# A change to a kernel

A Trainium2 kernel in raw Bass. Each change is traced through the code before it is run; then its result is given, and at the end why.

## The reference

~~~python
import numpy as np
import jax
import jax.numpy as jnp
def _softmax(x, axis=-1):
    return jax.nn.softmax(x, axis=axis)
def _gelu(x):
    return jax.nn.gelu(x, approximate=True)
def _silu(x):
    return jax.nn.silu(x)
def _sigmoid(x):
    return jax.nn.sigmoid(x)
def _layernorm(x, axis=-1, eps=1e-05):
    m = jnp.mean(x, axis=axis, keepdims=True)
    v = jnp.var(x, axis=axis, keepdims=True)
    return (x - m) / jnp.sqrt(v + eps)
def _scatter_add(tgt, idx, src, axis=0):
    return tgt.at[idx].add(src)
def _segment_sum(src, seg, n):
    return jax.ops.segment_sum(src, seg, n)
kernel_name = 'mk_adj_preln_d1_adj_r2_4ea8b2'
def setup_inputs(seed: int=0):
    np.random.seed(seed)
    _w = jnp.asarray
    def _rec_inputs():
        import jax
        import jax.numpy as jnp
        _gk = jax.random.key(seed)
        x = -0.0002928 + 1 * jax.random.normal(jax.random.fold_in(_gk, 1), (8192, 128), jnp.float32)
        _w = (1.0 + jnp.arange(8192, dtype=jnp.float32)) ** (-0.5)
        _w = _w / _w.mean()
        _pij = jnp.clip(0.000488281 * _w[:, None] * _w[None, :], 0.0, 1.0)
        _a = jax.random.uniform(jax.random.fold_in(_gk, 2), (8192, 8192)) < _pij
        _a = jnp.logical_or(_a, jnp.eye(8192, dtype=bool))
        _af = _a.astype(jnp.float32)
        _af = _af * jax.random.uniform(jax.random.fold_in(_gk, 3), (8192, 8192), jnp.float32, 0.05, 1)
        adj = _af
        return (x, adj)
    x, adj = _rec_inputs()
    def _L0_gnn_setup():
        import jax, jax.numpy as jnp
        import numpy as np
        N, D_IN, D_OUT = (8192, 128, 128)
        key = jax.random.key(seed)
        k1, k2, k3, k4 = jax.random.split(key, 4)
        x = jax.random.normal(k1, (N, D_IN), dtype=jnp.float32)
        adj = jax.random.uniform(k2, (N, N), dtype=jnp.float32)
        W = jax.random.normal(k3, (D_IN, D_OUT), dtype=jnp.float32) / np.sqrt(D_IN)
        b = jax.random.normal(k4, (D_OUT,), dtype=jnp.float32) * 0.01
        return {'x': x, 'adj': adj, 'W': W, 'b': b}
    _L0_gnn_all = _L0_gnn_setup()
    _L0_gnn_in = {k: v for k, v in _L0_gnn_all.items() if k in ('W', 'b')}
    del _L0_gnn_all
    return {'x': x, 'adj': adj, 'L0_gnn_W': _L0_gnn_in['W'], 'L0_gnn_b': _L0_gnn_in['b']}
def reference(x, adj, L0_gnn_W, L0_gnn_b):
    import jax
    import jax.numpy as jnp
    def _L0_gnn_ref(x, adj, W, b):
        import jax, jax.numpy as jnp
        import numpy as np
        N, D_IN, D_OUT = (8192, 128, 128)
        support = jnp.matmul(x, W)
        out = jnp.matmul(adj, support) + b
        return jax.nn.relu(out)
    h = jnp.maximum(_layernorm(x, axis=-1), 0.0)
    x = x + _L0_gnn_ref(h, adj, L0_gnn_W, L0_gnn_b)
    return x
_drawn_inputs = setup_inputs
def setup_inputs(seed=0):
    import zlib
    import numpy as np
    out = dict(_drawn_inputs(seed))
    spreads = {}
    factors = {'L0_gnn_b': 8.0}
    for name, (base, spread) in spreads.items():
        noise = np.random.default_rng([zlib.crc32(name.encode()), seed]).standard_normal(out[name].shape)
        drawn = base * np.exp(spread * noise) if base else spread * noise
        out[name] = jnp.asarray(drawn.astype(out[name].dtype))
    for name, factor in factors.items():
        out[name] = (out[name] * factor).astype(out[name].dtype)
    return out
~~~

## The kernel

This version passes the check below. Lines that stand in the diff are not repeated here, as marked.

~~~python
# ... lines 1 to 3 stand in the diff
P = 128
BANK = 512
N = 8192
TILES = N // P
COL_BLOCKS = N // BANK
PSUM_BANKS = 8
WIDTHS = [6, 2, 6, 2]
DEPTHS = [1, 3, 1, 3]
FIRST_BLOCK = [0, 6, 8, 14]
FIRST_BANK = [0, 6, 0, 6]
STEPS = [-(-TILES // d) for d in DEPTHS]
FIRST_STEP = [sum(STEPS[:g]) for g in range(len(WIDTHS))]
ALL_STEPS = sum(STEPS)
# ... lines 17 to 24 stand in the diff
PROJECT_AFTER, RELU_AFTER, STORE_AFTER = 1, 4, 9
OUT_SLOTS = 2
EPS = 1e-5
ALU = mybir.AluOpType
ACT = mybir.ActivationFunctionType
AXIS = mybir.AxisListType
F32 = mybir.dt.float32
F32R = mybir.dt.float32r
def group_of(t):
    return max(g for g in range(len(WIDTHS)) if FIRST_STEP[g] <= t)
# ... lines 35 to 40 stand in the diff
    for g in range(len(WIDTHS) - 1):
        for c in range(WIDTHS[g]):
            if FIRST_STEP[g + 1] + DRAIN_AT[c] + after == t:
                return FIRST_BLOCK[g] + c
    return None
# ... lines 46 to 52 stand in the diff
        def sem(name):
            return ctx.enter_context(nc.semaphore(name))
        raw = sb("raw", [P, RAW_SLOTS, WIDEST])
        high = sb("high", [P, HIGH_SLOTS, WIDEST], F32R)
        low = sb("low", [P, LOW_SLOTS, WIDEST], F32R)
        h_high = sb("h_high", [P, TILES, P], F32R)
        h_low = sb("h_low", [P, TILES, P], F32R)
        x_sb = sb("x_sb", [P, X_SLOTS, BANK])
        z_sb = sb("z_sb", [P, Z_SLOTS, BANK])
        squares = sb("squares", [P, 4, P])
        neg_sum = sb("neg_sum", [P, TILES])
        neg_mean = sb("neg_mean", [P, TILES])
        sum_squares = sb("sum_squares", [P, TILES])
# ... lines 66 to 71 stand in the diff
        bias = sb("bias", [P, 1])
        sum_high = sb("sum_high", [P, OUT_SLOTS, BANK], F32R)
# ... lines 74 to 87 stand in the diff
        var_ready = sem("var_ready")
        rstd_ready = sem("rstd_ready")
        z_ready = sem("z_ready")
        h_high_ready = sem("h_high_ready")
# ... lines 92 to 101 stand in the diff
        products_done = sem("products_done")
        closing_products = sem("closing_products")
        sum_high_ready = sem("sum_high_ready")
        sum_low_ready = sem("sum_low_ready")
        projected = sem("projected")
        relu_ready = sem("relu_ready")
        output_ready = sem("output_ready")
        stored = [sem(f"stored{s}") for s in range(X_SLOTS)]
        block = ctx.enter_context(nc.Block())
# ... lines 111 to 169 stand in the diff
                n = drained_at(t, STORE_AFTER)
                if n is not None:
                    store(n)
            for t in range(ALL_STEPS, ALL_STEPS + STORE_AFTER):
                n = drained_at(t, STORE_AFTER)
                if n is not None:
                    store(n)
            for n in range(FIRST_BLOCK[-1], COL_BLOCKS):
                load_residual(n)
            for n in range(FIRST_BLOCK[-1], COL_BLOCKS):
                store(n)
            for s in range(X_SLOTS):
                sp.wait_ge(stored[s], 16 * (COL_BLOCKS // X_SLOTS))
        @block.gpsimd
        def _(pool):
            nc.gpsimd.memset(minus_half[:, :], -0.5).then_inc(constants_ready, 1)
            pool.wait_ge(constants_ready, 1)
            for j, (first, end) in enumerate(BATCHES):
# ... lines 188 to 196 stand in the diff
                                            x_sb[:, x_slot(j), cols],
                                            neg_mean[:, t:t + 1], rstd[:, t:t + 1],
                                            ALU.add, ALU.mult).then_inc(z_ready, 1)
# ... lines 200 to 226 stand in the diff
                nc.scalar.activation(sum_high[:, n % OUT_SLOTS, :], banks[:, bank_of(n), :],
                                     ACT.Copy).then_inc(sum_high_ready, 1)
            def relu(n):
                act.wait_ge(projected, n + 1)
                if n >= OUT_SLOTS:
# ... lines 232 to 275 stand in the diff
                    sum_to_high(n)
                n = drained_at(t, RELU_AFTER)
                if n is not None:
                    relu(n)
            for c in range(WIDTHS[-1]):
                act.wait_ge(closing_products, c + 1)
                sum_to_high(FIRST_BLOCK[-1] + c)
            for c in range(WIDTHS[-1]):
                relu(FIRST_BLOCK[-1] + c)
        @block.vector
# ... lines 286 to 324 stand in the diff
                                        sum_high[:, n % OUT_SLOTS, :].bitcast(F32),
                                        ALU.subtract).then_inc(sum_low_ready, 1)
            def add_x(n):
                dve.wait_ge(relu_ready, n + 1)
# ... lines 329 to 377 stand in the diff
                n = drained_at(t, RELU_AFTER)
                if n is not None:
                    add_x(n)
            for c in range(WIDTHS[-1]):
                sum_to_low(FIRST_BLOCK[-1] + c)
            for c in range(WIDTHS[-1]):
                add_x(FIRST_BLOCK[-1] + c)
        @block.tensor
        def _(pe):
            def product(t, c, k, h, tile, slot, start=False, stop=False):
                g = group_of(t)
                at = (c * depth_of(t) + k) * BANK
# ... lines 390 to 401 stand in the diff
                if n == 0:
                    pe.wait_ge(W_low_ready, 1)
                pe.wait_ge(sum_low_ready, n + 1)
                nc.tensor.matmul(out, W_high[:, :], sum_high[:, slot, :], start=True, stop=False)
# ... lines 406 to 446 stand in the diff
                    project(n)
# ... lines 448 to 458 stand in the diff
            for c in range(WIDTHS[g]):
                project(FIRST_BLOCK[g] + c)
def kernel(x, adj, L0_gnn_W, L0_gnn_b):
    import numpy as np
    import concourse.bacc as bacc
# ... lines 464 to 486 stand in the diff
~~~

## The check

Each version is built for the chip and then run in the instruction-level simulator with its race detector on. The run must end, and the outputs must be finite and agree with the reference within bounds. A version can fail by a data race, a semaphore race, a deadlock, NaN or inf, wrong values, a read of memory that it has not written, or a refusal by the build. The simulator fills memory that was never written with NaN and refuses most reads of bytes that still belong to an earlier tile.

## Change 1, to the kernel above

~~~diff
--- before.py
+++ after.py
@@ -1,3 +1,4 @@
+import itertools
 from contextlib import ExitStack
 import concourse.bass as bass
 from concourse import mybir
@@ -17,8 +18,9 @@
 LAST = ALL_STEPS - 1
 RAW_SLOTS, HIGH_SLOTS, LOW_SLOTS = 4, 3, 2
 WIDEST = max(w * d for w, d in zip(WIDTHS, DEPTHS)) * BANK
-OPENING = [1, 1, 2, 2]
 BATCHES = [(0, 1), (1, 4)] + [(t, t + 4) for t in range(4, TILES, 4)]
+EARLY = 4
+WARMING = 8
 X_SLOTS = 4
 Z_SLOTS = 2
 DRAIN_AT = [3, 6, 8, 11, 13, 16]
@@ -35,6 +37,46 @@
 def depth_of(t):
     g = group_of(t)
     return min(DEPTHS[g], TILES - (t - FIRST_STEP[g]) * DEPTHS[g])
+def split_of(t):
+    if t == 0:
+        return [1, 1, 2, 2]
+    if t < 6:
+        return [2, 2, 2]
+    if t < 32:
+        return [3, 3]
+    g = group_of(t)
+    return [1] * WIDTHS[g] if t == LAST else [WIDTHS[g]]
+def blocks_of(t, i):
+    start = sum(split_of(t)[:i])
+    return range(start, start + split_of(t)[i])
+def columns_of(t, i):
+    blocks = blocks_of(t, i)
+    deep = depth_of(t) * BANK
+    return slice(blocks[0] * deep, (blocks[-1] + 1) * deep)
+HALVED_BEFORE = [0, 0]
+def halved(t, i=None):
+    while len(HALVED_BEFORE) <= t:
+        HALVED_BEFORE.append(HALVED_BEFORE[-1] + len(split_of(len(HALVED_BEFORE) - 1)))
+    return HALVED_BEFORE[t] + (len(split_of(t)) if i is None else i + 1)
+def landed(t, i):
+    return 16 * len([s for s in range(t % RAW_SLOTS, t + 1, RAW_SLOTS) if i < len(split_of(s))])
+def squares_at(t):
+    if t in (2, 3):
+        return 3, range(8 + (t - 2) * 2, 10 + (t - 2) * 2)
+    j = t // 4 + 3
+    if t >= 4 and t % 4 in (1, 2) and j < len(BATCHES):
+        at = BATCHES[j][0] + (t % 4 - 1) * 2
+        return j, range(at, at + 2)
+    return None
+def mean_at(t):
+    j = 3 if t == 1 else t // 4 + 3 if t >= 4 and t % 4 == 0 else None
+    return j if j is not None and j < len(BATCHES) else None
+def variance_at(t):
+    j = 3 if t == 3 else t // 4 + 3 if t >= 4 and t % 4 == 2 else None
+    return j if j is not None and j < len(BATCHES) else None
+def rectified_at(t):
+    j = t // 4 + 2 if t % 4 == 2 else None
+    return j if j is not None and j < len(BATCHES) else None
 def x_slot(j):
     return max(j - 1, 0) % X_SLOTS
 def drained_at(t, after):
@@ -46,7 +88,7 @@
 def bank_of(n):
     g = max(g for g in range(len(WIDTHS)) if FIRST_BLOCK[g] <= n)
     return FIRST_BANK[g] + n - FIRST_BLOCK[g]
-def gnn_layer(nc, x_rows, x_blocks, adj_groups, W, b, out_blocks):
+def gnn_layer(nc, x_batches, x_blocks, adj_piece, W, b, out_blocks):
     with ExitStack() as ctx:
         def sb(name, shape, dt=F32):
             return ctx.enter_context(nc.sbuf_tensor(name, shape, dt))
@@ -66,6 +108,10 @@
         var_eps = sb("var_eps", [P, TILES])
         minus_half = sb("minus_half", [P, TILES])
         rstd = sb("rstd", [P, TILES])
+        warm = sb("warm", [P, P])
+        h_first = sb("h_first", [P, P])
+        stats = sb("stats", [P, 5, 6])
+        moments = sb("moments", [P, 5, 2])
         W_sb = sb("W_sb", [P, P])
         W_high = sb("W_high", [P, P], F32R)
         W_low = sb("W_low", [P, P], F32R)
@@ -74,14 +120,20 @@
         sum_low = sb("sum_low", [P, OUT_SLOTS, BANK], F32R)
         relu_out = sb("relu_out", [P, OUT_SLOTS, BANK])
         banks = ctx.enter_context(nc.psum_tensor("banks", [P, PSUM_BANKS, BANK], F32))
-        raw_landed = [sem(f"raw_landed{s}") for s in range(RAW_SLOTS)]
-        opening_landed = [sem(f"opening_landed{i}") for i in range(len(OPENING))]
-        closing_landed = [sem(f"closing_landed{c}") for c in range(WIDTHS[-1])]
+        raw_landed = [[sem(f"raw_landed{s}_{i}") for i in range(4 if s == 0 else 3)] for s in range(RAW_SLOTS)]
         x_landed = [sem(f"x_landed{s}") for s in range(X_SLOTS)]
         x_first_landed = sem("x_first_landed")
         res_landed = [sem(f"res_landed{s}") for s in range(X_SLOTS)]
         params_landed = sem("params_landed")
         constants_ready = sem("constants_ready")
+        warm_ready = sem("warm_ready")
+        stats_ready = sem("stats_ready")
+        moments_ready = sem("moments_ready")
+        centre_ready = sem("centre_ready")
+        centred = sem("centred")
+        h_first_ready = sem("h_first_ready")
+        early_high = sem("early_high")
+        early_low = sem("early_low")
         summed = sem("summed")
         mean_ready = sem("mean_ready")
         squared = sem("squared")
@@ -92,10 +144,6 @@
         h_low_ready = sem("h_low_ready")
         W_high_ready = sem("W_high_ready")
         W_low_ready = sem("W_low_ready")
-        opening_high = sem("opening_high")
-        opening_low = sem("opening_low")
-        closing_high = sem("closing_high")
-        closing_low = sem("closing_low")
         high_ready = sem("high_ready")
         low_ready = sem("low_ready")
         high_used = sem("high_used")
@@ -111,59 +159,45 @@
         def columns(t):
             g = group_of(t)
             return WIDTHS[g] * depth_of(t) * BANK
-        def landed(t):
-            return 16 * len([s for s in range(1, t + 1) if s % RAW_SLOTS == t % RAW_SLOTS])
         def x_landed_count(j):
             return 16 * len([i for i in range(1, j + 1) if x_slot(i) == x_slot(j)])
         @block.sync
         def _(sp):
             def load_x(j):
-                if j > X_SLOTS:
-                    sp.wait_ge(z_ready, BATCHES[j - X_SLOTS][1])
-                first, end = BATCHES[j]
-                at = first % 4
-                into = x_sb[:, x_slot(j), at * P:(at + end - first) * P]
-                sp.dma_start(into, x_rows[:, first * P:end * P]) \
-                  .then_inc(x_first_landed if j == 0 else x_landed[x_slot(j)], 16)
+                if j == 5:
+                    sp.wait_ge(centred, EARLY)
+                    sp.wait_ge(squared, BATCHES[1][1] - BATCHES[1][0])
+                if j > 5:
+                    sp.wait_ge(z_ready, BATCHES[j - X_SLOTS][1] - EARLY)
+                sp.dma_start(x_sb[:, x_slot(j), :], x_batches[j]).then_inc(x_landed[x_slot(j)], 16)
+            def load_piece(t, i):
+                sp.dma_start(raw[:, t % RAW_SLOTS, columns_of(t, i)], adj_piece(t, i)) \
+                  .then_inc(raw_landed[t % RAW_SLOTS][i], 16)
             def load_residual(n):
                 if n < X_SLOTS:
-                    sp.wait_ge(z_ready, TILES)
+                    sp.wait_ge(z_ready, TILES - EARLY)
                 else:
                     sp.wait_ge(stored[n % X_SLOTS], 16 * (n // X_SLOTS))
                 sp.dma_start(x_sb[:, n % X_SLOTS, :], x_blocks[n]).then_inc(res_landed[n % X_SLOTS], 16)
             def store(n):
                 sp.wait_ge(output_ready, n + 1)
                 sp.dma_start(out_blocks[n], x_sb[:, n % X_SLOTS, :]).then_inc(stored[n % X_SLOTS], 16)
-            load_x(0)
-            start = 0
-            for i, width in enumerate(OPENING):
-                cols = slice(start * BANK, (start + width) * BANK)
-                sp.dma_start(raw[:, 0, cols], adj_groups[0][0][:, cols]).then_inc(opening_landed[i], 16)
-                start += width
-                if i == 0:
-                    load_x(1)
-                if i == 1:
-                    load_x(2)
-                if i == 2:
-                    load_x(3)
-            sp.dma_start(W_sb[:, :], W).then_inc(params_landed, 16)
-            sp.dma_start(bias[:, :], b).then_inc(params_landed, 16)
+            for i in range(len(split_of(0))):
+                load_piece(0, i)
             for t in range(1, ALL_STEPS):
-                g = group_of(t)
-                s = t - FIRST_STEP[g]
-                if g == 0 and s % 4 == 1 and s // 4 + 4 < len(BATCHES):
-                    load_x(s // 4 + 4)
-                if t >= RAW_SLOTS:
-                    sp.wait_ge(low_ready, t - RAW_SLOTS + 1)
-                if t == LAST:
-                    half = columns(t) // WIDTHS[g]
-                    for c in range(WIDTHS[g]):
-                        cols = slice(c * half, (c + 1) * half)
-                        sp.dma_start(raw[:, t % RAW_SLOTS, cols], adj_groups[g][s][:, cols]) \
-                          .then_inc(closing_landed[c], 16)
-                else:
-                    sp.dma_start(raw[:, t % RAW_SLOTS, 0:columns(t)], adj_groups[g][s]) \
-                      .then_inc(raw_landed[t % RAW_SLOTS], 16)
+                if t in (2, 3):
+                    load_x(t + 1)
+                if t >= 4 and t % 4 == 1 and t // 4 + 4 < len(BATCHES):
+                    load_x(t // 4 + 4)
+                if t == RAW_SLOTS:
+                    sp.wait_ge(products_done, 1)
+                if t > RAW_SLOTS:
+                    sp.wait_ge(low_ready, halved(t - RAW_SLOTS))
+                for i in range(len(split_of(t))):
+                    load_piece(t, i)
+                if t == 7:
+                    sp.dma_start(W_sb[:, :], W).then_inc(params_landed, 16)
+                    sp.dma_start(bias[:, :], b).then_inc(params_landed, 16)
                 n = drained_at(t, 0)
                 if n is not None:
                     load_residual(n)
@@ -188,9 +222,15 @@
                 pool.wait_ge(var_ready, j + 1)
                 nc.gpsimd.tensor_tensor(rstd[:, first:end], var_eps[:, first:end],
                                         minus_half[:, first:end], ALU.pow).then_inc(rstd_ready, 1)
+                if j < 2:
+                    continue
                 pool.wait_ge(rstd_ready, j + 1)
-                if j >= 3:
-                    pool.wait_ge(h_low_ready, BATCHES[j - Z_SLOTS][1])
+                if j == 2:
+                    pool.wait_ge(centre_ready, 2)
+                if j == 3:
+                    pool.wait_ge(early_low, EARLY - 1)
+                if j > 3:
+                    pool.wait_ge(h_low_ready, BATCHES[j - Z_SLOTS][1] - EARLY)
                 for t in range(first, end):
                     cols = slice(t % 4 * P, t % 4 * P + P)
                     nc.gpsimd.tensor_scalar(z_sb[:, x_slot(j) % Z_SLOTS, cols],
@@ -200,27 +240,21 @@
         @block.scalar
         def _(act):
             def square(j, tiles):
-                act.wait_ge(mean_ready, j + 1)
+                act.wait_ge(mean_ready, 1 if j == 1 else j - 1)
                 for t in tiles:
                     cols = slice(t % 4 * P, t % 4 * P + P)
-                    if t >= 4:
-                        act.wait_ge(squared, t - 3)
-                    nc.scalar.activation(squares[:, t % 4, :], x_sb[:, x_slot(j), cols], ACT.Square,
+                    before = t - 1 if j == 1 else t - 5
+                    if before >= 4:
+                        act.wait_ge(squared, before - 3)
+                    nc.scalar.activation(squares[:, before % 4, :], x_sb[:, x_slot(j), cols], ACT.Square,
                                          bias=neg_mean[:, t:t + 1],
                                          accum_out=sum_squares[:, t:t + 1]).then_inc(squared, 1)
             def rectify(j):
                 first, end = BATCHES[j]
-                act.wait_ge(z_ready, end)
-                at = first % 4
+                act.wait_ge(z_ready, end - EARLY)
                 nc.scalar.activation(h_high[:, first:end, :],
-                                     z_sb[:, x_slot(j) % Z_SLOTS, at * P:(at + end - first) * P]
-                                     .rearrange("p (t d) -> p t d", d=P),
+                                     z_sb[:, x_slot(j) % Z_SLOTS, :].rearrange("p (t d) -> p t d", d=P),
                                      ACT.Relu).then_inc(h_high_ready, 1)
-            def opening(i):
-                start = sum(OPENING[:i])
-                cols = slice(start * BANK, (start + OPENING[i]) * BANK)
-                act.wait_ge(opening_landed[i], 16)
-                nc.scalar.activation(high[:, 0, cols], raw[:, 0, cols], ACT.Copy).then_inc(opening_high, 1)
             def sum_to_high(n):
                 if n >= OUT_SLOTS:
                     act.wait_ge(projected, n - OUT_SLOTS + 1)
@@ -232,44 +266,26 @@
                     act.wait_ge(output_ready, n - OUT_SLOTS + 1)
                 nc.scalar.activation(relu_out[:, n % OUT_SLOTS, :], banks[:, bank_of(n), :], ACT.Relu,
                                      bias=bias[:, 0:1]).then_inc(relu_ready, 1)
-            square(0, range(0, 1))
-            opening(0)
-            rectify(0)
-            opening(1)
+            act.dma_start(x_sb[:, 0, 0:P], x_batches[0]).then_inc(x_first_landed, 16)
+            act.dma_start(x_sb[:, 0, P:BANK], x_batches[1]).then_inc(x_landed[0], 16)
+            act.dma_start(x_sb[:, 1, :], x_batches[2]).then_inc(x_landed[1], 16)
             square(1, range(1, 4))
-            opening(2)
-            rectify(1)
-            opening(3)
-            act.wait_ge(params_landed, 32)
-            nc.scalar.activation(W_high[:, :], W_sb[:, :], ACT.Copy).then_inc(W_high_ready, 1)
-            square(2, range(4, 8))
             for t in range(1, ALL_STEPS):
-                g = group_of(t)
-                s = t - FIRST_STEP[g]
-                if t >= HIGH_SLOTS:
-                    act.wait_ge(low_ready, t - HIGH_SLOTS + 1)
-                    act.wait_ge(high_used, t - HIGH_SLOTS + 1)
-                if t == LAST:
-                    half = columns(t) // WIDTHS[g]
-                    for c in range(WIDTHS[g]):
-                        cols = slice(c * half, (c + 1) * half)
-                        act.wait_ge(closing_landed[c], 16)
-                        nc.scalar.activation(high[:, t % HIGH_SLOTS, cols], raw[:, t % RAW_SLOTS, cols],
-                                             ACT.Copy).then_inc(closing_high, 1)
-                else:
-                    act.wait_ge(raw_landed[t % RAW_SLOTS], landed(t))
-                    nc.scalar.activation(high[:, t % HIGH_SLOTS, 0:columns(t)],
-                                         raw[:, t % RAW_SLOTS, 0:columns(t)],
+                if t > HIGH_SLOTS:
+                    act.wait_ge(low_ready, halved(t - HIGH_SLOTS))
+                    act.wait_ge(high_used, t - HIGH_SLOTS)
+                for i in range(len(split_of(t))):
+                    cols = columns_of(t, i)
+                    act.wait_ge(raw_landed[t % RAW_SLOTS][i], landed(t, i))
+                    nc.scalar.activation(high[:, t % HIGH_SLOTS, cols], raw[:, t % RAW_SLOTS, cols],
                                          ACT.Copy).then_inc(high_ready, 1)
-                if g == 0:
-                    j = t // 4 + 3
-                    if t % 4 == 1 and j < len(BATCHES):
-                        square(j, range(BATCHES[j][0], BATCHES[j][0] + 2))
-                    if t % 4 == 2:
-                        if j < len(BATCHES):
-                            square(j, range(BATCHES[j][0] + 2, BATCHES[j][1]))
-                        if j - 1 < len(BATCHES):
-                            rectify(j - 1)
+                if squares_at(t) is not None:
+                    square(*squares_at(t))
+                if rectified_at(t) is not None:
+                    rectify(rectified_at(t))
+                if t == 9:
+                    act.wait_ge(params_landed, 32)
+                    nc.scalar.activation(W_high[:, :], W_sb[:, :], ACT.Copy).then_inc(W_high_ready, 1)
                 n = drained_at(t, 0)
                 if n is not None:
                     act.wait_ge(products_done, FIRST_STEP[group_of(t)])
@@ -286,39 +302,52 @@
         def _(dve):
             def mean(j):
                 first, end = BATCHES[j]
+                order = 1 if j == 1 else j - 1
                 at = first % 4
-                if j == 0:
-                    dve.wait_ge(x_first_landed, 16)
-                else:
-                    dve.wait_ge(x_landed[x_slot(j)], x_landed_count(j))
+                dve.wait_ge(x_landed[x_slot(j)], x_landed_count(j))
                 nc.vector.tensor_reduce(neg_sum[:, first:end],
                                         x_sb[:, x_slot(j), at * P:(at + end - first) * P]
                                         .rearrange("p (t d) -> p t d", d=P),
                                         AXIS.X, ALU.add, negate=True).then_inc(summed, 1)
-                dve.wait_ge(summed, j + 1)
+                dve.wait_ge(summed, order)
                 nc.vector.tensor_scalar(neg_mean[:, first:end], neg_sum[:, first:end], 1.0 / P, None,
                                         ALU.mult).then_inc(mean_ready, 1)
             def variance(j):
                 first, end = BATCHES[j]
-                dve.wait_ge(squared, end)
+                dve.wait_ge(squared, end - 1 if j == 1 else end - 5)
                 nc.vector.tensor_scalar(var_eps[:, first:end], sum_squares[:, first:end], 1.0 / P, EPS,
                                         ALU.mult, ALU.add).then_inc(var_ready, 1)
+            def statistics(at, t, j):
+                cols = slice(t % 4 * P, t % 4 * P + P)
+                nc.vector.bn_stats(stats[:, at, :], x_sb[:, x_slot(j), cols]).then_inc(stats_ready, 1)
+            def aggregate(at):
+                nc.vector.bn_aggr(moments[:, at, :], stats[:, at, :]).then_inc(moments_ready, 1)
+            def var_and_mean(at, first, end):
+                here = slice(at, at + end - first)
+                nc.vector.tensor_scalar(var_eps[:, first:end], moments[:, here, 1], EPS, None,
+                                        ALU.add).then_inc(var_ready, 1)
+                nc.vector.tensor_scalar(neg_mean[:, first:end], moments[:, here, 0], -1.0, None,
+                                        ALU.mult).then_inc(centre_ready, 1)
+            def centre(t):
+                cols = slice(t % 4 * P, t % 4 * P + P)
+                nc.vector.tensor_scalar(z_sb[:, 0, cols], x_sb[:, 0, cols], neg_mean[:, t:t + 1], 0.0,
+                                        ALU.add, ALU.max).then_inc(centred, 1)
+            def early_halves(t):
+                cols = slice(t % 4 * P, t % 4 * P + P)
+                nc.vector.tensor_scalar(h_high[:, t, :], z_sb[:, 0, cols], rstd[:, t:t + 1], None,
+                                        ALU.mult).then_inc(early_high, 1)
+                dve.wait_ge(early_high, t)
+                nc.vector.scalar_tensor_tensor(h_low[:, t, :], z_sb[:, 0, cols], rstd[:, t:t + 1],
+                                               h_high[:, t, :].bitcast(F32),
+                                               ALU.mult, ALU.subtract).then_inc(early_low, 1)
             def rectified_low(j):
                 first, end = BATCHES[j]
-                at = first % 4
-                dve.wait_ge(h_high_ready, j + 1)
+                dve.wait_ge(h_high_ready, j - 1)
                 nc.vector.scalar_tensor_tensor(h_low[:, first:end, :],
-                                               z_sb[:, x_slot(j) % Z_SLOTS, at * P:(at + end - first) * P]
+                                               z_sb[:, x_slot(j) % Z_SLOTS, :]
                                                .rearrange("p (t d) -> p t d", d=P),
                                                0.0, h_high[:, first:end, :].bitcast(F32),
                                                ALU.max, ALU.subtract).then_inc(h_low_ready, end - first)
-            def opening(i):
-                start = sum(OPENING[:i])
-                cols = slice(start * BANK, (start + OPENING[i]) * BANK)
-                dve.wait_ge(opening_high, i + 1)
-                last = nc.vector.tensor_tensor(low[:, 0, cols], raw[:, 0, cols],
-                                               high[:, 0, cols].bitcast(F32), ALU.subtract)
-                last.then_inc(opening_low if i < len(OPENING) - 1 else low_ready, 1)
             def sum_to_low(n):
                 dve.wait_ge(sum_high_ready, n + 1)
                 nc.vector.tensor_tensor(sum_low[:, n % OUT_SLOTS, :], banks[:, bank_of(n), :],
@@ -329,49 +358,62 @@
                 dve.wait_ge(res_landed[n % X_SLOTS], 16 * (n // X_SLOTS + 1))
                 nc.vector.tensor_tensor(x_sb[:, n % X_SLOTS, :], x_sb[:, n % X_SLOTS, :],
                                         relu_out[:, n % OUT_SLOTS, :], ALU.add).then_inc(output_ready, 1)
-            mean(0)
-            variance(0)
-            rectified_low(0)
-            opening(0)
+            nc.vector.memset(warm[:, :], 0.0).then_inc(warm_ready, 1)
+            dve.wait_ge(x_first_landed, 16)
+            statistics(0, 0, 0)
+            dve.wait_ge(stats_ready, 1)
+            aggregate(0)
+            dve.wait_ge(moments_ready, 1)
+            var_and_mean(0, 0, 1)
+            dve.wait_ge(centre_ready, 1)
+            centre(0)
+            dve.wait_ge(centred, 1)
+            dve.wait_ge(rstd_ready, 1)
+            nc.vector.tensor_scalar(h_first[:, :], z_sb[:, 0, 0:P], rstd[:, 0:1], None,
+                                    ALU.mult).then_inc(h_first_ready, 1)
             mean(1)
-            opening(1)
+            dve.wait_ge(mean_ready, 1)
+            for t in range(1, 4):
+                centre(t)
+            dve.wait_ge(x_landed[1], 16)
+            for t in range(4, 8):
+                statistics(t - 3, t, 2)
             variance(1)
-            mean(2)
-            opening(2)
-            rectified_low(1)
-            opening(3)
-            variance(2)
-            mean(3)
-            dve.wait_ge(W_high_ready, 1)
-            nc.vector.tensor_tensor(W_low[:, :], W_sb[:, :], W_high[:, :].bitcast(F32),
-                                    ALU.subtract).then_inc(W_low_ready, 1)
+            dve.wait_ge(stats_ready, 5)
+            for t in range(4, 8):
+                aggregate(t - 3)
+            dve.wait_ge(moments_ready, 5)
+            var_and_mean(1, 4, 8)
+            dve.wait_ge(centred, EARLY)
+            dve.wait_ge(rstd_ready, 2)
+            for t in range(1, 4):
+                early_halves(t)
             for t in range(1, ALL_STEPS):
-                g = group_of(t)
                 if t >= LOW_SLOTS:
                     dve.wait_ge(products_done, t - LOW_SLOTS + 1)
-                if t == LAST:
-                    half = columns(t) // WIDTHS[g]
-                    for c in range(WIDTHS[g]):
-                        cols = slice(c * half, (c + 1) * half)
-                        dve.wait_ge(closing_high, c + 1)
-                        nc.vector.tensor_tensor(low[:, t % LOW_SLOTS, cols], raw[:, t % RAW_SLOTS, cols],
-                                                high[:, t % HIGH_SLOTS, cols].bitcast(F32),
-                                                ALU.subtract).then_inc(closing_low, 1)
-                else:
-                    dve.wait_ge(high_ready, t)
-                    nc.vector.tensor_tensor(low[:, t % LOW_SLOTS, 0:columns(t)],
-                                            raw[:, t % RAW_SLOTS, 0:columns(t)],
-                                            high[:, t % HIGH_SLOTS, 0:columns(t)].bitcast(F32),
+                for i in range(len(split_of(t))):
+                    cols = columns_of(t, i)
+                    dve.wait_ge(high_ready, halved(t, i))
+                    nc.vector.tensor_tensor(low[:, t % LOW_SLOTS, cols], raw[:, t % RAW_SLOTS, cols],
+                                            high[:, t % HIGH_SLOTS, cols].bitcast(F32),
                                             ALU.subtract).then_inc(low_ready, 1)
-                if g == 0:
-                    j = t // 4 + 3
-                    if t % 4 == 0 and j < len(BATCHES):
-                        mean(j)
-                    if t % 4 == 2:
-                        if j < len(BATCHES):
-                            variance(j)
-                        if j - 1 < len(BATCHES):
-                            rectified_low(j - 1)
+                if mean_at(t) is not None:
+                    mean(mean_at(t))
+                if variance_at(t) is not None:
+                    variance(variance_at(t))
+                if rectified_at(t) is not None:
+                    rectified_low(rectified_at(t))
+                if t == 9:
+                    dve.wait_ge(h_first_ready, 1)
+                    nc.vector.tensor_scalar(h_high[:, 0, :], h_first[:, :], 1.0, None,
+                                            ALU.mult).then_inc(early_high, 1)
+                    dve.wait_ge(early_high, EARLY)
+                    nc.vector.tensor_tensor(h_low[:, 0, :], h_first[:, :], h_high[:, 0, :].bitcast(F32),
+                                            ALU.subtract).then_inc(early_low, 1)
+                if t == 13:
+                    dve.wait_ge(W_high_ready, 1)
+                    nc.vector.tensor_tensor(W_low[:, :], W_sb[:, :], W_high[:, :].bitcast(F32),
+                                            ALU.subtract).then_inc(W_low_ready, 1)
                 n = drained_at(t, 0)
                 if n is not None:
                     sum_to_low(n)
@@ -390,12 +432,18 @@
                 return nc.tensor.matmul(banks[:, FIRST_BANK[g] + c, :],
                                         h[:, (t - FIRST_STEP[g]) * DEPTHS[g] + k, :],
                                         tile[:, slot, at:at + BANK], start=start, stop=stop)
-            def h_is_there(t, sem_of, counts_tiles):
-                if group_of(t) > 0:
-                    return
-                j = max(j for j in range(len(BATCHES)) if BATCHES[j][0] <= t)
-                if t == BATCHES[j][0]:
-                    pe.wait_ge(sem_of, BATCHES[j][1] if counts_tiles else j + 1)
+            def high_is_there(t):
+                if t < EARLY:
+                    pe.wait_ge(early_high, t)
+                elif t < TILES and t % 4 == 0:
+                    pe.wait_ge(h_high_ready, t // 4)
+            def low_is_there(t):
+                if t < EARLY:
+                    pe.wait_ge(early_low, t)
+                elif t < TILES and t % 4 == 0:
+                    pe.wait_ge(h_low_ready, t)
+                elif t == TILES:
+                    pe.wait_ge(early_low, EARLY)
             def project(n):
                 slot = n % OUT_SLOTS
                 out = banks[:, bank_of(n), :]
@@ -406,41 +454,43 @@
                 nc.tensor.matmul(out, W_low[:, :], sum_high[:, slot, :], start=False, stop=False)
                 nc.tensor.matmul(out, W_high[:, :], sum_low[:, slot, :], start=False, stop=True) \
                   .then_inc(projected, 1)
-            h_is_there(0, h_high_ready, False)
-            for i in range(len(OPENING)):
-                pe.wait_ge(opening_high, i + 1)
-                if i == 0:
-                    pe.wait_ge(h_low_ready, 1)
-                for c in range(sum(OPENING[:i]), sum(OPENING[:i + 1])):
-                    product(0, c, 0, h_high, high, 0, start=True)
-                    last = product(0, c, 0, h_low, high, 0)
-            last.then_inc(high_used, 1)
-            for i in range(len(OPENING)):
-                if i < len(OPENING) - 1:
-                    pe.wait_ge(opening_low, i + 1)
-                else:
-                    pe.wait_ge(low_ready, 1)
-                for c in range(sum(OPENING[:i]), sum(OPENING[:i + 1])):
-                    last = product(0, c, 0, h_high, low, 0)
+            pe.wait_ge(warm_ready, 1)
+            for _ in range(WARMING):
+                nc.tensor.matmul(banks[:, PSUM_BANKS - 1, 0:P], warm[:, :], warm[:, :], start=True, stop=True)
+            pe.wait_ge(h_first_ready, 1)
+            for i in range(len(split_of(0))):
+                pe.wait_ge(raw_landed[0][i], 16)
+                for c in blocks_of(0, i):
+                    last = nc.tensor.matmul(banks[:, FIRST_BANK[0] + c, :], h_first[:, :],
+                                            raw[:, 0, c * BANK:(c + 1) * BANK], start=True, stop=False)
             last.then_inc(products_done, 1)
             for t in range(1, LAST):
                 g = group_of(t)
                 s = t - FIRST_STEP[g]
-                order = [(c, k) for k in range(depth_of(t)) for c in range(WIDTHS[g])]
                 opens, closes = s == 0, s == STEPS[g] - 1
-                pe.wait_ge(high_ready, t)
-                h_is_there(t, h_high_ready, False)
+                depths = range(depth_of(t))
+                pieces = range(len(split_of(t)))
                 if opens and g >= 2:
                     pe.wait_ge(relu_ready, FIRST_BLOCK[g - 1])
-                for c, k in order:
-                    product(t, c, k, h_high, high, t % HIGH_SLOTS, start=opens and k == 0)
-                h_is_there(t, h_low_ready, True)
-                for c, k in order:
-                    last = product(t, c, k, h_low, high, t % HIGH_SLOTS)
+                for i in pieces:
+                    pe.wait_ge(high_ready, halved(t, i))
+                    if i == 0:
+                        high_is_there(t)
+                    for k in depths:
+                        for c in blocks_of(t, i):
+                            product(t, c, k, h_high, high, t % HIGH_SLOTS, start=opens and k == 0)
+                    if i == 0:
+                        low_is_there(t)
+                    for k in depths:
+                        for c in blocks_of(t, i):
+                            last = product(t, c, k, h_low, high, t % HIGH_SLOTS)
                 last.then_inc(high_used, 1)
-                pe.wait_ge(low_ready, t + 1)
-                for c, k in order:
-                    last = product(t, c, k, h_high, low, t % LOW_SLOTS, stop=closes and k == depth_of(t) - 1)
+                for i in pieces:
+                    pe.wait_ge(low_ready, halved(t, i))
+                    for k in depths:
+                        for c in blocks_of(t, i):
+                            last = product(t, c, k, h_high, low, t % LOW_SLOTS,
+                                           stop=closes and k == depth_of(t) - 1)
                 last.then_inc(products_done, 1)
                 n = drained_at(t, PROJECT_AFTER)
                 if n is not None:
@@ -448,11 +498,11 @@
             t = LAST
             g = group_of(t)
             for c in range(WIDTHS[g]):
-                pe.wait_ge(closing_high, c + 1)
+                pe.wait_ge(high_ready, halved(t, c))
                 for k in range(depth_of(t)):
                     product(t, c, k, h_high, high, t % HIGH_SLOTS)
                     product(t, c, k, h_low, high, t % HIGH_SLOTS)
-                pe.wait_ge(closing_low, c + 1)
+                pe.wait_ge(low_ready, halved(t, c))
                 for k in range(depth_of(t)):
                     last = product(t, c, k, h_high, low, t % LOW_SLOTS, stop=k == depth_of(t) - 1)
                 last.then_inc(closing_products, 1)
@@ -464,23 +514,32 @@
     from concourse.bass_utils import run_bass_kernel_spmd
     nc = bacc.Bacc("TRN2", target_bir_lowering=False, num_devices=1)
     x, adj = np.asarray(x), np.asarray(adj)
+    tiles = x.reshape(TILES, P, P).transpose(1, 0, 2)
     arrays = {
-        "x_rows": np.ascontiguousarray(x.reshape(TILES, P, P).transpose(1, 0, 2)).reshape(P, TILES * P),
         "x_blocks": np.ascontiguousarray(x.T.reshape(P, COL_BLOCKS, BANK).transpose(1, 0, 2)),
         "W": np.ascontiguousarray(L0_gnn_W),
         "b": np.ascontiguousarray(L0_gnn_b).reshape(P, 1),
     }
-    for g, (first, width, depth) in enumerate(zip(FIRST_BLOCK, WIDTHS, DEPTHS)):
-        rows = adj[first * BANK:(first + width) * BANK].reshape(width, BANK, TILES, P)
-        for part, k0, k1, deep in (("", 0, TILES // depth * depth, depth), ("_end", TILES // depth * depth, TILES, 1)):
-            if k1 > k0:
-                tiles = rows[:, :, k0:k1].reshape(width, BANK, (k1 - k0) // deep, deep, P)
-                arrays[f"adj{g}{part}"] = np.ascontiguousarray(tiles.transpose(2, 4, 0, 3, 1)) \
-                    .reshape((k1 - k0) // deep, P, width * deep * BANK)
+    for j, (first, end) in enumerate(BATCHES):
+        arrays[f"x{j}"] = np.ascontiguousarray(tiles[:, first:end]).reshape(P, (end - first) * P)
+    of = {}
+    runs = [list(run) for _, run in itertools.groupby(range(ALL_STEPS),
+                                                      lambda t: (group_of(t), depth_of(t), split_of(t)))]
+    for run in runs:
+        g, deep = group_of(run[0]), depth_of(run[0])
+        k0 = (run[0] - FIRST_STEP[g]) * DEPTHS[g]
+        rows = adj[FIRST_BLOCK[g] * BANK:(FIRST_BLOCK[g] + WIDTHS[g]) * BANK, k0 * P:(k0 + len(run) * deep) * P]
+        rows = rows.reshape(WIDTHS[g], BANK, len(run), deep, P)
+        for i in range(len(split_of(run[0]))):
+            name = f"adj{run[0]}_{i}"
+            blocks = blocks_of(run[0], i)
+            part = rows[blocks[0]:blocks[-1] + 1].transpose(2, 4, 0, 3, 1)
+            arrays[name] = np.ascontiguousarray(part).reshape(len(run), P, len(blocks) * deep * BANK)
+            for at, t in enumerate(run):
+                of[t, i] = name, at
     ap = {name: nc.dram_tensor(name, a.shape, F32, kind="ExternalInput").ap() for name, a in arrays.items()}
     out = nc.dram_tensor("out_blocks", (COL_BLOCKS, P, BANK), F32, kind="ExternalOutput").ap()
-    adj_groups = [[ap[f"adj{g}{part}"][s] for part in ("", "_end") if f"adj{g}{part}" in arrays
-                   for s in range(arrays[f"adj{g}{part}"].shape[0])] for g in range(len(WIDTHS))]
-    gnn_layer(nc, ap["x_rows"], ap["x_blocks"], adj_groups, ap["W"], ap["b"], out)
+    gnn_layer(nc, [ap[f"x{j}"] for j in range(len(BATCHES))], ap["x_blocks"],
+              lambda t, i: ap[of[t, i][0]][of[t, i][1]], ap["W"], ap["b"], out)
     result = run_bass_kernel_spmd(nc, [arrays], core_ids=[0]).results[0]["out_blocks"]
     return np.ascontiguousarray(result.transpose(0, 2, 1)).reshape(N, P)
~~~

### Trace

1. The diff, in order.
- Constants: `OPENING` goes; `EARLY = 4` and `WARMING = 8` come.
- Helpers `split_of`, `columns_of`, `halved`, `landed`, `squares_at`, `mean_at`, `variance_at`, `rectified_at` are new.
- Tensors: `warm`, `h_first`, `stats`, `moments`. Semaphores: per-piece `raw_landed`, and `warm_ready` to `early_low`.
- Sync: adjacency loaded by pieces, x batches 3 on, W and b after t=7.
- GpSimd: z only from j=2.
- Scalar: x batches 0 to 2 by its own DMA queue, no opening copies, shifted counts.
- Vector: bn statistics for tiles 0 and 4 to 7, `centre`, `early_halves`, tile 0 halves at t=9.
- Tensor: warming matmuls in bank 7, a plain fp32 product for tile 0, loops by piece.
- Host: per-batch x arrays and per-run adjacency arrays.

2. Geometry. STEPS are 64, 22, 64, 22, so LAST is 171. `halved`: the list starts [0, 0], and HALVED_BEFORE[2] = 0 + len(split_of(1)) = 3. So halved(1,0)=1, halved(1)=3, halved(2)=6. Step 0 adds nothing, and neither `high_ready` nor `low_ready` is incremented for it. The counts agree.

3. Raw slots. Slot 0 has four semaphores, the others three; steps 1 to 5 have three pieces, 6 to 31 two, later ones one, LAST two. landed(4,0) counts steps 0 and 4, giving 32. Does t=4 overwrite raw while tile 0 is being read? Only PE reads it, and `sp.wait_ge(products_done, 1)` closes that. For t=5, low_ready 3 covers step 1, and the low subtraction follows the high copy. At LAST, landed counts only steps having piece 1, as the DMAs do.

4. High and low slots. Step 0 no longer fills high slot 0, so t=3 may write it freely. At t=4 the waits are low_ready 3 and high_used 1; `high_used` now starts at step 1, so 1 means step 1, the former user of slot 1. At LAST high_used 168 is step 168. Low at t=3 waits for products_done 2, which is step 1; at LAST it waits for 170, which is step 169.

5. x batches. x_slot is 0,0,1,2,3,0,1 for j=0..6. Batch 0 uses `x_first_landed`; batch 1 takes x_landed[0] to 16, and batch 5 to 32. Batch 5 overwrites slot 0 after centred 4 and squared 3. The remaining readers, bn_stats of tile 0 and mean(1), were waited for by DVE through stats_ready 1 and summed 1 before the last centring. Batch 6 at t=9 waits for z_ready 4, and z of batch 2 follows centre_ready 2, after the statistics. Batch 7 waits for z_ready 8, batch 3. The last load is at t=49, j=16.

6. Statistics counts. var_ready goes 1 (tile 0), 2 (variance(1)), 3 (tiles 4 to 7), then 4 for j=3 at t=3, 5 at t=6, and 17 at t=54. GpSimd waits j+1, in that same order. mean(3) has order 2, at t=1; mean(4) order 3, at t=4; mean(16) at t=52. Squares: `before` is 0,1,2 for tiles 1 to 3 and 3 for tile 8, so there is no gap. Tile 9 has before=4 and waits for squared 1, the earlier user of squares slot 0. variance(3) waits for 7 = 3+4, and variance(16) for 59, the total.

7. Are `moments` read under the right slots? aggregate fills 0, then 1 to 4; `var_and_mean(1, 4, 8)` reads slice(1,5) after moments_ready 5. Columns 0 and 1 serve as mean and variance. The Trainium skill does not state the layout of bn_aggr; a two-dimensional [P,6] operand there is an unproved shape.

8. z slots. centre writes z slot 0 after neg_mean: centre_ready 1 for tile 0, mean_ready 1 for 1 to 3. h_first waits for centred 1 and rstd_ready 1; early_halves for centred 4 and rstd_ready 2. GpSimd's batch 3 writes z slot 0 after early_low 3. Does that cover the h_first read of columns 0:128, whose own semaphore GpSimd never waits on? It is an earlier DVE instruction, and the VectorE queue is strict FIFO by the Trainium skill's "PSUM — Partial Sum Buffer". More firmly, its VectorE page says that the next op does not start until the pipe empties, and many ops, several with waits on their predecessors, lie between. The read is past. Batch 4 (z slot 1) waits for h_low_ready 4, batch 2's low half; batch 5 waits for 8.

9. h availability on PE. Step 1 waits for early_high 1 and early_low 1, written by early_halves(1); step 3 for 3. Step 4 needs h_high_ready 1: rectify(2) at t=2 gives it. Step 60 needs 15: j=2..16 makes 15, the last at t=58. h_low_ready at step 60 is 60 = 15*4.

10. Tile 0 in later groups. At t=64 PE reads h_high[:, 0] and high_is_there(64) waits for nothing. Is that a race? DVE writes it at t=9, then executes `dve.wait_ge(early_high, EARLY)`, and only afterwards increments low_ready for step 10; PE has waited for halved(10) and beyond. That orders it. h_low[:, 0] gets the direct wait at t == TILES.

11. PSUM. Tile 0 opens banks 0 to 5 with start=True, and steps 1 to 63 have `opens` false. Fp32 and F32R products both accumulate fp32. The warming matmuls leave zeros in bank 7, reopened with start at t=64. PE order holds between them. Group 2 waits for relu_ready 6 before any piece, group 3 for 8.

12. Deadlock. Scalar issues its DMAs, then square(1) waits for mean_ready 1, which needs the DVE prefix and GpSimd's first pow only. DVE's t=1 mean(3) needs batch 3, sent by sync at t=2 without a wait. Sync t=4 needs only tile 0 products. GpSimd j=3 needs DVE t=3, which needs squared 7 from Scalar t=3, and that has no slot wait. rectify(3) at t=6 follows. Params are sent at t=7 and awaited at t=9. Residual loads wait for z_ready 60, exactly the total. No cycle appears.

13. Host arrays. `rows` has axes (block, column, step, depth, P); the transpose (2,4,0,3,1) matches `(c * depth + k) * BANK`. The runs split at group, depth and split changes; LAST has k0 = 21*3 = 63.

14. Space per partition: raw 49152, high 36864, low 24576, h 65536, x 8192, z 4096, squares 2048, six statistics tensors 1536, W three times 1536, bias 4, three output buffers 12288, new 1184. The sum is 207012 against about 212,800 usable; about 5,800 remain.

15. Weighing. Every shifted count met its increments at first, middle and last trips. The riskiest new access is PE's read of h_high[:, 0] at t=64, closed by `dve.wait_ge(early_high, EARLY)` before later low_ready increments. What remains open is the form of the bn_stats and bn_aggr operands. The forecast is that the version passes.

Verdict before the run: it passes the check (chance of passing: 87 in 100).

### Result

The version passed the check. It also gave the right result on a Trainium2 chip.

## Why change 1 passed

A near version failed with a data race:

~~~text
RaceCondition: Single-core race (core 0)
READ(neg_mean) without proper synchronization with prior op WRITE(neg_mean) which is DVE instruction #23, but this READ is only synchronized with DVE instructions through #22.
Prior Instruction I-1717 : DVE TensorScalarPtr out=[dt.float32@neg_mean_set+4:[[64, 128], [1, 4]]] in=[dt.float32@moments_set+2:[[10, 128], [2, 4]], -1] op0=AluOpType.mult reverse0=False op1=AluOpType.bypass reverse1=False apply_transpose=False is_tensor_scalar_addr=False is_scalar_tensor_tensor=False is_tensor_tensor_scan=False negate_second_output=False  update:S[centre_ready]++1
[cut]
~~~

From that version to this one:

~~~diff
--- before.py
+++ after.py
@@ -226,4 +226,6 @@
                     continue
                 pool.wait_ge(rstd_ready, j + 1)
+                if j == 2:
+                    pool.wait_ge(centre_ready, 2)
                 if j == 3:
                     pool.wait_ge(early_low, EARLY - 1)
~~~

The easiest place to break is GpSimd's read of `neg_mean[:, t:t + 1]` for tiles 4 to 7. `var_and_mean(1, 4, 8)` makes two writes: first `var_eps` with `var_ready`, then `neg_mean` with `centre_ready`. At j=2 GpSimd waits for var_ready 3, runs its pow and waits for rstd_ready 3. That chain reaches only the first write. The line `pool.wait_ge(centre_ready, 2)` reaches the second: count 1 is tile 0, count 2 is tiles 4 to 7.

The near version lacks exactly this wait. Its message names the write I-1717, DVE #23, at `neg_mean_set+4` with four elements, multiplied by -1 and updating `centre_ready`, and says that the read is ordered only through #22. By the printed order #22 is the `var_eps` instruction. The message as printed does not name the reader. Likely it is GpSimd's `tensor_scalar` of batch 2, since `square` and `centre` read other tiles.

The deciding rule comes from the message and the code: a semaphore incremented by a compute instruction covers that instruction and the earlier compute instructions of the same engine, and not the instruction issued next. Later batches are safe through `mean_ready`, on which `square` waits before the variance.

The trace in hindsight. The forecast was right, but the main risk was not closed for its own bytes. Step 5 used centre_ready 2 only for the x slot, and step 6 checked `var_ready` without asking which write carries `neg_mean`. Step 15 named `h_high[:, 0]` at t=64 as riskiest; that access is ordered as step 10 says.

Step 8 is false in "the next op does not start until the pipe empties": the Trainium skill's VectorE page adds that a next op that is not held starts earlier. The code closes this read: `h_first_ready`, then PE's products_done 1, which DVE awaits at t=2 before var_ready 4, which GpSimd needs for batch 3.

The pass settles step 7's doubt about the `bn_stats` and `bn_aggr` operands. The other counts and the 207012-byte sum recount correctly.

To carry over. When one helper issues two writes with separate semaphores and a consumer on another engine reads both results, check that the consumer's waits reach the later write too, and not only the first through a derived value.
